# A change to a kernel

A Trainium2 kernel in raw Bass. Each change is traced through the code before it is run; then its result is given, and at the end why.

## The inputs

The reference program's inputs, by name, type and shape:

~~~text
L0_attn_x: float32 [1, 2048, 128]
L0_attn_ln1_w: float32 [128]
L0_attn_mu_r: float32 [128]
L0_attn_mu_k: float32 [128]
L0_attn_mu_v: float32 [128]
L0_attn_mu_w: float32 [128]
L0_attn_mu_g: float32 [128]
L0_attn_Wr: float32 [128, 128]
L0_attn_Wk: float32 [128, 128]
L0_attn_Wv: float32 [128, 128]
L0_attn_Wg: float32 [128, 128]
L0_attn_Wo: float32 [128, 128]
L0_attn_w0: float32 [128]
L0_attn_wA: float32 [128, 64]
L0_attn_wB: float32 [64, 128]
L0_attn_u: float32 [16, 8]
L0_attn_gn_w: float32 [16, 8]
L0_attn_gn_b: float32 [16, 8]
L0_attn_ln2_w: float32 [128]
L0_attn_ffn_w1: float32 [128, 512]
L0_attn_ffn_w2: float32 [512, 128]
L0_ffn_w_switch: float32 [128, 8]
L0_ffn_b_switch: float32 [8]
L0_ffn_w1: float32 [8, 128, 512]
L0_ffn_b1: float32 [8, 512]
L0_ffn_w2: float32 [8, 512, 128]
L0_ffn_b2: float32 [8, 128]
L0_c: float32 [1, 128]
L0_wmod: float32 [128, 768]
L1_attn_in_proj_w: float32 [512, 128]
L1_attn_conv_w: float32 [256, 1, 4]
L1_attn_conv_b: float32 [256]
L1_attn_x_proj_w: float32 [296, 256]
L1_attn_dt_proj_w: float32 [256, 8]
L1_attn_dt_proj_b: float32 [256]
L1_attn_A_log: float32 [256, 16]
L1_attn_D_param: float32 [256]
L1_attn_out_proj_w: float32 [128, 256]
L1_ffn_gate_w: float32 [16, 128]
L1_ffn_expert_bias: float32 [16]
L1_ffn_w_gate: float32 [16, 128, 128]
L1_ffn_w_up: float32 [16, 128, 128]
L1_ffn_w_down: float32 [16, 128, 128]
L1_ffn_shared_gate_w: float32 [128, 128]
L1_ffn_shared_up_w: float32 [128, 128]
L1_ffn_shared_down_w: float32 [128, 128]
L1_c: float32 [1, 128]
L1_wmod: float32 [128, 768]
~~~

## The kernel

This version passes the check below. Parts that the changes do not touch are left out, as marked.

~~~python
# ... lines 1 to 3 stand in the diff
P = 128
T = 2048
N = 512
NCH = T // N
WD_AT = 38600
ARENA_W = WD_AT + 3 * 17 * P
NT = T // P
H, DK = 16, 8
LORA = 64
F = 512
NF = F // P
E0 = 8
CAP = int(0.5 * T / E0)
EPS_LN, EPS_RMS, EPS_GN = 1e-5, 1e-6, 1e-5
GATE_FLOOR = 0.25
NS = 16
DI = 2
KC = 4
DTR = 8
E1, TOPK = 16, 8
# ... lines 24 to 45 stand in the diff
H_RING = 3
WD_PARTS, WD_STEP = 9, 6
SPLIT_AT = {18 + 4 * k: k for k in range(WD_PARTS)}
CARRY_TURNS = 2
# ... lines 50 to 52 left out
GATE_ACT = {2: ("gate", 0, 1), 3: ("gate", 1, 1), 4: ("gate", 0, 2), 6: ("gate", 1, 2), 8: ("gate", 0, 3), 10: ("gate", 1, 3),
# ... lines 54 to 57 left out
C_RING, DBU_RING, PR_RING, ST_RING = 4, 6, 2 * LAG, 8
ROUTE_SCALE = 2.826
# ... lines 60 to 67 left out
WC = {"in": 2 * DI * P, "xp": DI * (DI * P + 3 * 2 * NS + DTR), "dtp": DI * P, "out": DI * P, "gate": E1, "g_bias": NT // NCH * E1}
# ... lines 69 to 71 left out
def columns(widths):
    at, out = 0, {}
# ... lines 74 to 92 left out
def one(*steps):
    return [(s, 0) for s in steps]
def sequences():
    pe, act, dve, pool = [], [], [], []
    engines = {"pe": pe, "act": act, "dve": dve, "pool": pool}
    def add(to, *parts):
        for part in parts:
# ... lines 100 to 178 left out
    conv = lambda c, i: ([("xb1_scaled", i)] if c else []) + [(f"conv{c}_{j}", i) for j in range(KC - 1)]
# ... lines 180 to 185 left out
    add(act, [("sqE", 0)], ln_rs(0), [("sqE", 1)], ln_rs(1), xb_copy(0), [("sqE", 2)], ln_rs(2), xb_copy(1), [("sqE", 3)], ln_rs(3), one("a_exp"),
        xb_copy(2), u(0), xb_copy(3), z_silu(0), raw(0), u(1), [("gate0_tanh", 0)], raw(1), u(2), [("gate1_tanh", 0)], raw(2), u(3),
        [("bc_mid", 0)], sp(0), raw(3), [("bc_mid", 1)], sp(1), [("bc_mid", 2), ("bc_mid", 3)], sp(2), sp(3))
    add(dve, [("kept_x", 0), ("kept_x", 1)], sums(0), places(3), one("xb_zero"), [("kept_x", 2)], sums(1), norm_e(0), [("kept_x", 3)], sums(2), norm_e(1), sums(3), conv(0, 0), norm_e(2), conv(1, 0), norm_e(3),
        conv(0, 1), conv(1, 1), conv(0, 2), conv(1, 2), [("bc_r1", 0)], conv(0, 3), conv(1, 3), one("a_neg", "st_zero"), [("bc_r1", 1), ("bc_r1", 2), ("bc_r1", 3)],
# ... lines 191 to 198 stand in the diff
        mi, e = divmod(m, E1 + 1)
        if q < NQ:
            act += [(f"c_copy{n}", i), (f"dec{n}_0", i), (f"dec{n}_1", i)]
            pe += [(f"b{n}", i), (f"c{n}", i)]
            if q < LAG:
# ... lines 204 to 224 stand in the diff
        side_add("act", q)
# ... lines 226 to 233 stand in the diff
            act.append((f"h_hi{(m - 1) % (E1 + 1)}", (m - 1) // (E1 + 1)))
        if q + 1 < NQ:
            dve.append((f"dbu{(q + 1) % NS}", (q + 1) // NS))
        if q < NQ:
            dve += [(f"st{n}_0", i), (f"st{n}_1", i)]
            pool += [(f"sc{n}_0", i), (f"sc{n}_1", i)]
            if q in STEP_POOL:
                pool.append(STEP_POOL[q])
# ... lines 242 to 250 stand in the diff
            pool.append((f"h_lo{e}", mi))
            if mi and e == LAG_E + 1:
                dve.append(("x_out", mi - 1))
    dve.append(("x_out", NCH - 1))
    return {"pe": pe, "act": act, "dve": dve, "pool": pool}
SCALE_AT = NT - 5
# ... lines 257 to 264 stand in the diff
    f32r = mybir.dt.float32r
    ALU = mybir.AluOpType
    ACT = mybir.ActivationFunctionType
    AX = mybir.AxisListType.X
    SEQ = sequences()
    count = {step: (e, k + 1) for e, steps in SEQ.items() for k, step in enumerate(steps)}
    assert len(count) == sum(map(len, SEQ.values()))
# ... lines 272 to 275 left out
    wc_at, wc_n = columns(WC)
    ctx = ExitStack()
    with ctx:
        def sb(name, shape, dt=f32):
            return ctx.enter_context(nc.sbuf_tensor(name, shape, dt))
        def sem(name):
            return ctx.enter_context(nc.semaphore(name))
# ... lines 283 to 285 left out
        rows = nc.dram_tensor("weight_rows", (NCH * E1, N), f32, kind="Internal").ap()
# ... lines 287 to 294 left out
        def upto(step, i=0):
            engine, n = count[step, i]
            return finished[engine], n
        def done(step, i=0):
            engine, n = count[step, i]
            assert order[engine].pop(0) == (step, i), (step, i)
            return finished[engine], 1
# ... lines 302 to 307 left out
        X = sb("x", [P, T])
        vec = sb("vec", [P, len(VEC)])
        core = sb("core", [P, core_n])
        mod = sb("mod", [P, 12])
        mtmp = sb("mtmp", [P, 24])
        wC = sb("wC", [P, wc_n])
# ... lines 314 to 317 left out
        ABASE = sb("abase", [P, DI * NS])
# ... lines 319 to 324 left out
        ps = ctx.enter_context(nc.psum_tensor("ps", [P, 8 * N], f32))
        def col(name):
            k = VEC.index(name)
            return vec[:, k:k + 1]
        def area(at, n):
            return ARENA[:, at:at + n]
        def CORE_(name):
            a, w = core_at[name]
            return core[:, a:a + w]
        def C(name, part=slice(None)):
            a, w = cst_at[name]
            return cst[part, a:a + w]
        def W(name, part=slice(None)):
# ... lines 338 to 342 left out
        def WC_(name):
            a, w = wc_at[name]
            return wC[:, a:a + w]
        wd_flat = over_arena("wD", WD_AT, 3 * (E1 + 1) * P, f32r)
        SV = T + 1
        S = area(0, DK * SV).rearrange("p (v t) -> p v t", v=DK)
# ... lines 349 to 352 left out
        at = DK * SV
# ... lines 354 to 379 left out
        TB, HB, SLB, SCB = DEC, V, M2, K
        place_of = lambda i: PTS[(0, 1, 2, 0)[i]]
        HT = over_arena("h_turned", WD_AT, 2 * T, f32r).rearrange("p (s t) -> p s t", s=2)
        OH1 = over_arena("onehot", WD_AT + 2 * T, T, f32r).rearrange("p (s c) -> p s c", s=2)
        YB = over_arena("y", WD_AT, 2 * E0 * P, f32r).rearrange("p (s e m) -> p s e m", s=2, e=E0)
        Y32 = area(33000, 2 * P).rearrange("p (s m) -> p s m", s=2)
        at = DK * SV + 7 * T
        BUF = area(at, E0 * CAP)
        HS = area(at + 1024, 2 * N).rearrange("p (s f t) -> p s f t", s=2, f=NF)
# ... lines 389 to 401 left out
        at = wide_at
        U, Z, DTG, DU = (area(at + j * DI * T, DI * T).rearrange("p (c t) -> p c t", c=DI) for j in range(4))
# ... lines 404 to 413 left out
        PRC = ring(area(prc_at, PR_RING * N), PR_RING)
# ... lines 415 to 420 left out
        HD, TF = Z[:, 0, :], Z[:, 1, :]
        x_parts = over_arena("x_parts", wide_at, 2 * T, f32r).rearrange("p (s t) -> p s t", s=2)
        w_parts = [w.rearrange("p (k m) -> p k m", k=WM) for w in (over_arena("w_hi", whi_at, WM * P, f32r), wd_flat)]
        at = 16400 + 2 * DI * T
        HWP = over_arena("h_parts", at, 8 * N, f32r).rearrange("p (s r t) -> p s r t", s=2, r=4)
        at += DI * T
        HH, HW, SG = (ring(area(at + k * H_RING * N, n * N), n) for k, n in enumerate((H_RING, H_RING, 2)))
        assert at + (2 * H_RING + 2) * N <= wide_at + 4 * DI * T
# ... lines 429 to 440 stand in the diff
            return ps[0:rows, (4 * h + i) * N:(4 * h + i + 1) * N]
        def bank(b, lo=0, hi=P):
            return ps[lo:hi, b * N:(b + 1) * N]
        modcol = lambda layer, k: mod[:, 6 * layer + k:6 * layer + k + 1]
        SA, CA, GA, SB_, CB, GB = range(6)
        block = ctx.enter_context(nc.Block())
        def bcast(col2, e):
            return col2.unsqueeze(2).to_broadcast([P, col2.shape[1], e])
# ... lines 449 to 452 left out
        def _(sp):
# ... lines 454 to 504 left out
        def _(pe):
            mm = nc.tensor.matmul
# ... lines 507 to 520 left out
            for layer in range(2):
                for k in range(6):
                    j = 6 * layer + k
                    last = mm(ps[:, 7 * N + j:7 * N + j + 1], wmod[:, layer, k * P:(k + 1) * P],
# ... lines 525 to 542 left out
            for q in range(NR + LAG_R - 1):
                i, v = q // DK, ORDER[q % DK]
                if q < NR:
                    if q >= 4:
                        pe.wait_ge(*column("spread_copy{}" if kv_aside(q - 4) else "scan{}", q - 4))
                    for part, ready in enumerate(("v_hi", "v_lo")):
                        pe.wait_ge(*upto(ready, i))
                        last = mm(bank(4 + q % 4), spread_r[:, v * P:(v + 1) * P], ch(v_parts[:, part, :], i), start=(part == 0), stop=(part == 1))
# ... lines 551 to 601 left out
            for t in range(NT):
                pe.wait_ge(*upto("modD", t // 4))
                last = mm(ps[:, t * E0:(t + 1) * E0], HB[:, t * P:(t + 1) * P], CB_("w_switch"), start=True, stop=True)
# ... lines 605 to 607 left out
                nc.tensor.transpose(ps[:, 4 * N + t * P:4 * N + (t + 1) * P], HB[:, t * P:(t + 1) * P], CORE_("eye")).then_inc(*done("h_turn", t))
# ... lines 609 to 616 left out
            nc.tensor.transpose(bank(1, 0, NT)[:, 2 * P:3 * P], tiny(9), CORE_("eye")).then_inc(*done("slot_turn"))
            for t in range(NT):
                if t == SCALE_AT:
                    pe.wait_ge(*upto("r_scale"))
                    nc.tensor.transpose(bank(2, 0, NT)[:, 2 * P:3 * P], tiny(4), CORE_("eye")).then_inc(*done("scale_turn"))
                pe.wait_ge(*upto("onehot", t))
                pe.wait_ge(*upto("h_turned_lo", t // 4))
                for part in range(2):
                    for j in range(2):
                        last = mm(bank(3 * j), HT[:, part, t * P:(t + 1) * P], OH1[:, t % 2, j * N:(j + 1) * N],
# ... lines 627 to 631 left out
            def e_up(e):
                for f in range(NF):
                    last = mm(bank(6 + e % 2)[:, f * P:(f + 1) * P], w1B[:, e, f * P:(f + 1) * P], BUF[:, e * CAP:(e + 1) * CAP], start=True, stop=True)
# ... lines 635 to 638 left out
            for e in range(E0):
# ... lines 640 to 645 left out
                for f in range(NF):
                    last = mm(o, HS[:, e % 2, f, :], w2B[:, e, f, :], start=(f == 0), stop=(f == NF - 1))
# ... lines 648 to 651 left out
            def combine(i):
                for e in range(E0):
                    pe.wait_ge(*upto(f"place{e}", i))
                    for part in range(2):
                        last = mm(half(0, i), YB[:, part, e, :], place_of(i)[:, e, :], start=(e == 0 and part == 0), stop=(e == E0 - 1 and part == 1))
# ... lines 657 to 692 left out
            def x_proj(out, i, col0, rows, cs=range(DI)):
                for c in cs:
                    b = c * XPW + col0
                    last = mm(out, WC_("xp")[:, b:b + rows], ch(U[:, c, :], i), start=(c == 0), stop=(c == DI - 1))
# ... lines 697 to 724 left out
            def gates(q):
                for step, i in GATE_PE.get(q, ()):
                    if step[0] == "z":
                        c = int(step[1])
                        pe.wait_ge(*upto(f"gate{c}_tanh", NCH - 1))
                        if i != 2:
                            pe.wait_ge(*upto(f"z{c}_half", {3: 2, 1: 3}[i]))
                        a = wc_at["in"][0] + DI * P
                        mm(bank(2 + c), wC[:, a + c * P:a + (c + 1) * P], ch(HC, i), start=True, stop=True).then_inc(*done(step, i))
                        continue
                    c = int(step[4])
                    split = (f"gate{c}a", i) in halves
                    cs = range(DI) if not split else range(1) if step[-1] == "a" else range(1, DI)
                    if 0 in cs and i > 1:
                        pe.wait_ge(*upto(f"gate{c}_tanh", i - 1))
                    x_proj(bank(2 + c), i, c * P, P, cs).then_inc(*done(step, i))
# ... lines 741 to 754 stand in the diff
                    pe.wait_ge(*upto(f"gated_{c}", i))
# ... lines 756 to 788 stand in the diff
                        pe.wait_ge(*upto(*wait_lo))
                    r = mm(out, w_parts[wp][:, k, :], x[xp], start=start and (wp, xp) == (0, 0), stop=stop and last)
                return r
            def down(m):
                i, e = divmod(m, E1 + 1)
                if e == 0:
                    pe.wait_ge(*(upto("x_out", i - 2) if i >= 2 else upto("lnF", i + 2)))
# ... lines 796 to 804 stand in the diff
                if m == 0:
                    pe.wait_ge(*upto(f"dbu{NS - 1}", NCH - 1))
                elif m == 1:
# ... lines 808 to 816 stand in the diff
                if n == 0:
                    pe.wait_ge(*upto("bc_lo", i))
                for kind, b, last_use, row in ("b", 4, "dbu{}", n), ("c", 5, "c_copy{}", NS + n):
                    if q:
                        pe.wait_ge(*turn(last_use, q - 1))
                    mm(bank(b), sel[:, row, :], BC[:, i * N:(i + 1) * N], start=True, stop=True).then_inc(*done(f"{kind}{n}", i))
                if q >= LAG:
# ... lines 824 to 835 stand in the diff
        def _(act):
            A = nc.scalar.activation
            def square_of(step, src, dst, waits, i):
# ... lines 839 to 844 left out
            def rsqrt_of(k, h, buf, eps, waits, i):
                for w in waits:
                    act.wait_ge(*upto(w, i))
                A(ch(buf, i), half(h, i), ACT.Ln, bias=eps).then_inc(*done(f"ln{k}", i))
# ... lines 849 to 961 left out
            def e_relu(e):
# ... lines 963 to 965 left out
                for f in range(NF):
                    last = A(HS[:, e % 2, f, :], bank(6 + e % 2)[:, f * P:(f + 1) * P], ACT.Relu, bias=expert_b1(e, f))
# ... lines 968 to 1046 left out
            def sq_f(i):
                act.wait_ge(*upto("centreF", i))
                A(ch(TF, i), bank(2 * (i % 2) + 1), ACT.Square).then_inc(*done("sqF", i))
            def rs_f(i):
                if i in (0, NCH - 1):
                    nc.scalar.preload_act_table_set("natural_log_exp_and_others")
                act.wait_ge(*upto("varF", i))
                A(ch(TF, i), bank(2 * (i % 2)), ACT.Ln, bias=col("eps5")).then_inc(*done("lnF", i))
                act.wait_ge(*upto("lnF", i))
# ... lines 1056 to 1070 stand in the diff
                act.wait_ge(*upto(f"c{n}", i))
                if q >= C_RING:
                    act.wait_ge(*turn("sc{}_1", q - C_RING))
                A(CBR[:, q % C_RING, :], bank(5), ACT.Copy).then_inc(*done(f"c_copy{n}", i))
                for c in range(DI):
                    if q:
                        act.wait_ge(*turn(f"st{{}}_{c}", q - 1))
                    if n == 0:
                        act.wait_ge(*upto(f"dtg_{c}", i))
                    A(bank(6 + c), ch(DTG[:, c, :], i), ACT.Exp,
                      scale=ABASE[:, c * NS + n:c * NS + n + 1]).then_inc(*done(f"dec{n}_{c}", i))
            def split(k):
                act.wait_ge(wd_loaded[k], 16)
                A(w_parts[0][:, wd_part(k), :], raw_part(k), ACT.Copy).then_inc(*done("w_hi", k))
            def turned(i):
                act.wait_ge(*upto("g_turn", i))
# ... lines 1087 to 1102 stand in the diff
            nc.scalar.preload_act_table_set("silu_and_others")
            def h_hi(q):
                i, e = divmod(q, E1 + 1)
                act.wait_ge(*upto(f"hw{e}" if e < E1 else f"hh{e}", i))
                if q >= 4:
                    act.wait_ge(*expert("hd{}", q - 4))
                A(HWP[:, 0, q % 4, :], (HW if e < E1 else HH)[:, q % H_RING, :], ACT.Copy).then_inc(*done(f"h_hi{e}", i))
            for q in range(TURNS):
                i, e = divmod(q, E1 + 1)
                side_work(NQ + q)
                act.wait_ge(*upto(f"hg{e}", i))
# ... lines 1114 to 1117 left out
                    h_hi(q - 1)
            h_hi(TURNS - 1)
        @block.vector
# ... lines 1121 to 1130 stand in the diff
            nc.vector.reciprocal(mtmp[:, 0:2], mtmp[:, 2:4]).then_inc(*done("c_recip"))
            dve.wait_ge(*upto("c_recip"))
            tt(mtmp[:, 4:6], mtmp[:, 0:2], vec[:, VEC.index("c0"):VEC.index("c1") + 1], ALU.mult).then_inc(*done("c_silu"))
            dve.wait_ge(*upto("mod"))
            nc.vector.tensor_copy(mod[:], ps[:, 7 * N:7 * N + 12]).then_inc(*done("mod_copy"))
# ... lines 1136 to 1140 left out
            ts(m3[:, :, 1], m3[:, :, 1], 1.0, None, ALU.add).then_inc(*done("mod_ca"))
            ts(g3, m3[:, :, 2], 0.0, None, ALU.is_ge).then_inc(*done("mod_sign"))
            dve.wait_ge(*upto("mod_sign"))
            ts(s3, g3, 2.0, -1.0, ALU.mult, ALU.add).then_inc(*done("mod_sign2"))
# ... lines 1145 to 1294 left out
            def e_relu(e):
# ... lines 1296 to 1298 left out
                for f in range(NF):
                    last = ts(HS[:, e % 2, f, :], bank(6 + e % 2)[:, f * P:(f + 1) * P], expert_b1(e, f), 0.0, ALU.add, ALU.max)
# ... lines 1301 to 1375 left out
            for c in range(DI):
                dve.wait_ge(*upto(f"sp_{c}", 0))
                stt(ch(DTG[:, c, :], 0), ch(DTG[:, c, :], 0), 2.0, step_size(c, 0), ALU.add, ALU.mult).then_inc(*done(f"dtg_{c}", 0))
            def dbu(q):
                i, n = divmod(q, NS)
# ... lines 1381 to 1383 left out
                if q >= DBU_RING // DI:
                    dve.wait_ge(*turn("st{}_1", q - DBU_RING // DI))
                a = (DI * q) % DBU_RING
                tt(DBU[:, a:a + DI, :], bank(4).unsqueeze(1).to_broadcast([P, DI, N]), DU[:, :, i * N:(i + 1) * N],
                   ALU.mult).then_inc(*done(f"dbu{n}", i))
            def x_mamba(i):
                dve.wait_ge(*upto("m_out", i))
                stt(ch(X, i), bank(2 * (i % 2)), modcol(1, GA), ch(X, i), ALU.mult, ALU.add).then_inc(*done("x_mamba", i))
# ... lines 1392 to 1400 stand in the diff
                for c in range(DI):
                    k = 2 * n + c
                    dve.wait_ge(*upto(f"dec{n}_{c}", i))
# ... lines 1404 to 1406 left out
                    nc.vector.tensor_tensor_scan(ST[:, k % ST_RING, :], bank(6 + c), DBU[:, (2 * q + c) % DBU_RING, :], CARRY[:, k:k + 1],
                                                 ALU.mult, ALU.add).then_inc(*done(f"st{n}_{c}", i))
            def carried(q):
# ... lines 1410 to 1451 stand in the diff
                states(q)
# ... lines 1453 to 1458 stand in the diff
                k = q % 2
                side_work(NQ + q)
                dve.wait_ge(*upto(f"silu{e}", i))
                dve.wait_ge(*upto(f"hu{e}", i))
# ... lines 1463 to 1465 left out
                tt(HH[:, h, :], bank(6 + k), SG[:, k, :], ALU.mult).then_inc(*done(f"hh{e}", i))
                if e < E1:
                    dve.wait_ge(*upto(f"hh{e}", i))
                    r = i * E1 + e
                    dve.wait_ge(row_loaded[r % W_SLOTS], 16 * (r // W_SLOTS + 1))
                    tt(HW[:, h, :], ROW[r % W_SLOTS], HH[:, h, :], ALU.mult).then_inc(*done(f"hw{e}", i))
                if i and e == LAG_E + 1:
# ... lines 1473 to 1475 left out
        def _(pool):
# ... lines 1477 to 1521 left out
            def dtg(c, i):
                pool.wait_ge(*upto(f"gate{c}_two", i))
                mul(ch(DTG[:, c, :], i), ch(DTG[:, c, :], i), step_size(c, i)).then_inc(*done(f"dtg_{c}", i))
            def du(c, i):
# ... lines 1526 to 1528 left out
                mul(ch(DU[:, c, :], i), ch(U[:, c, :], i), step_size(c, i)).then_inc(*done(f"du_{c}", i))
            def z_full(c, i):
                pool.wait_ge(*upto(f"z{c}_one", i))
                mul(ch(Z[:, c, :], i), ch(Z[:, c, :], i), ZT[c, i]).then_inc(*done(f"z{c}_full", i))
            bc_lo(0)
            for c in range(DI):
                du(c, 0)
            for i in range(1, NCH):
# ... lines 1537 to 1544 stand in the diff
                    pool.wait_ge(*upto(f"st{n}_{c}", i))
                    pool.wait_ge(*upto(f"c_copy{n}", i))
                    if q >= LAG:
                        pool.wait_ge(*turn(f"y{{}}_{c}", q - LAG))
                    mul(PRC[:, (2 * q + c) % PR_RING, :], ST[:, (2 * q + c) % ST_RING, :], CBR[:, q % C_RING, :]).then_inc(*done(f"sc{n}_{c}", i))
            def x_lo(i):
                pool.wait_ge(*upto("x_hi", i))
                nc.gpsimd.tensor_tensor(ch(x_parts[:, 1, :], i), ch(HD, i), ch(x_parts[:, 0, :], i).bitcast(f32), ALU.subtract).then_inc(*done("x_lo", i))
            def split(k):
                pool.wait_ge(*upto("w_hi", k))
                nc.gpsimd.tensor_tensor(w_parts[1][:, wd_part(k), :], raw_part(k), w_parts[0][:, wd_part(k), :].bitcast(f32),
                                        ALU.subtract).then_inc(*done("w_lo", k))
            def carry(q):
# ... lines 1558 to 1567 stand in the diff
                times_c(q)
                if q in STEP_POOL:
                    name, i = STEP_POOL[q]
# ... lines 1571 to 1576 left out
                side_work(q)
            for q in range(TURNS):
                i, e = divmod(q, E1 + 1)
                side_work(NQ + q)
# ... lines 1581 to 1586 left out
def kernel(**inputs):
# ... lines 1588 to 1611 left out
    dtp = np.zeros((P, DI * P), np.float32)
    dtp[BC3:BC3 + DTR] = M["dt_proj_w"].T
    wc = {"in": M["in_proj_w"].T, "xp": xp, "dtp": dtp, "out": M["out_proj_w"].T.reshape(DI, P, P).transpose(1, 0, 2).reshape(P, -1),
          "gate": F1["gate_w"].T, "g_bias": np.broadcast_to(np.tile(F1["expert_bias"], NT // NCH), (P, NT // NCH * E1))}
    wC = np.concatenate([wc[n] for n in WC], 1)
# ... lines 1617 to 1619 left out
    for c in range(DI):
        part = slice(c * P, (c + 1) * P)
# ... lines 1622 to 1625 left out
    eye = np.eye(P, dtype=np.float32)
# ... lines 1627 to 1639 left out
    core = np.concatenate([c[n].astype(np.float32) for n in CORE], 1)
# ... lines 1641 to 1656 left out
    for name, v in arrays.items():
        arrays[name] = v = np.ascontiguousarray(v)
        aps.append(nc.dram_tensor(f"in_{name}", v.shape, mybir.dt.from_np(v.dtype), kind="ExternalInput").ap())
# ... lines 1660 to 1663 left out
~~~

## The check

Each version is built for the chip and then run in the instruction-level simulator with its race detector on. The run must end, and the outputs must be finite and agree with the reference within bounds. A version can fail by a data race, a semaphore race, a deadlock, NaN or inf, wrong values, a read of memory that it has not written, or a refusal by the build. The simulator fills memory that was never written with NaN and refuses most reads of bytes that still belong to an earlier tile.

## Change 1, to the kernel above

~~~diff
--- before.py
+++ after.py
@@ -1,3 +1,4 @@
+import itertools
 from contextlib import ExitStack
 import concourse.bass as bass
 from concourse import mybir
@@ -24,22 +25,34 @@
 NQ = NCH * NS
 TURNS = NCH * (E1 + 1)
 LAG = 4
-SIDE = {"pe": {9: ["m_out"], 11: ["centreF"], 13: ["varF"], 15: ["g_router"]},
-        "act": {11: ["sqF"], 12: ["lnF", "rsF"], 14: ["g_act", "x_hi"]},
-        "dve": {4: ["skip_0", "skip_1"], 8: ["x_mamba"], 12: ["normF", "modF"]},
-        "pool": {5: ["gated_0", "gated_1"], 15: ["x_lo"]}}
-LAST_SIDE = {"pe": {10: ["m_out"], 13: ["centreF"], 16: ["varF"], 19: ["g_router"]},
-             "act": {14: ["sqF"], 17: ["lnF", "rsF"], 20: ["g_act", "x_hi"]},
-             "dve": {4: ["skip_0", "skip_1"], 11: ["x_mamba"], 18: ["normF", "modF"]},
-             "pool": {5: ["gated_0", "gated_1"], 21: ["x_lo"]}}
-def side_steps(engine, q):
-    return [(list(table[engine]).index(q - (i + 1) * NS), i) for i in range(NCH)
-            for table in (SIDE if i < NCH - 1 else LAST_SIDE,) if q - (i + 1) * NS in table[engine]]
-def side_names(engine, k, i):
-    return list((SIDE if i < NCH - 1 else LAST_SIDE)[engine].values())[k]
-GATE_AT = {start + k: (i, k) for i, start in enumerate((34, NQ + 5, NQ + 10, NQ + 22)) for k in range(4)}
-TURN_AT = {48: 0, NQ + 11: 1, NQ + 16: 2, NQ + 29: 3}
-TURN_BANK = (2, 1, 1, 1)
+LAST = NCH - 1
+SIDE_STEPS = {"y_copy": ["y_copy_0", "y_copy_1"], "gated": ["gated_0", "gated_1"], "rsF": ["lnF", "rsF"], "diag": ["diag_0", "diag_1"], "turned": ["g_turned"]}
+def chain(engine, names, first=NS):
+    return [((i + 1) * first + at, name, i) for i in range(LAST) for at, name in names if (engine, name, i) not in (("pe", "g_router", 1), ("act", "g_act", 1))]
+def by_turn(*parts):
+    table = {}
+    for q, name, i in sorted(itertools.chain(*parts), key=lambda item: item[0]):
+        table.setdefault(q, []).append((name, i))
+    return table
+SIDE_AT = {
+    "pe": by_turn(chain("pe", [(6, "m_out"), (8, "centreF"), (10, "varF"), (13, "g_router")]),
+                  [(62, "g_router", 1), (47, "g_turn", 0), (NQ + 9, "g_turn", 1), (NQ + 15, "g_turn", 2), (NQ + 28, "g_turn", LAST)],
+                  [(NQ + 8, "m_out", LAST), (NQ + 11, "centreF", LAST), (NQ + 13, "varF", LAST), (NQ + 17, "g_router", LAST)]),
+    "act": by_turn([(1, "diag", 0)], chain("act", [(3, "y_copy"), (6, "gam"), (8, "sqF"), (10, "rsF"), (11, "modF"), (12, "x_hi"), (13, "g_act")]),
+                   [(63, "g_act", 1), (48, "turned", 0), (NQ + 10, "turned", 1), (NQ + 16, "turned", 2), (NQ + 29, "turned", LAST)],
+                   [(NQ + 11, "sqF", LAST), (NQ + 14, "rsF", LAST), (NQ + 16, "modF", LAST), (NQ + 18, "g_act", LAST), (NQ + 19, "x_hi", LAST)]),
+    "dve": by_turn(chain("dve", [(9, "normF")]), [(NQ + 5, "gated", LAST), (NQ + 9, "x_mamba", LAST), (NQ + 15, "normF", LAST)],
+                   [(start + k // pace, f"gating{k}", i) for i, (start, pace) in enumerate(((28, 1), (NQ + 1, 4), (NQ + 6, 1), (NQ + 20, 1))) for k in range(4)]),
+    "pool": by_turn(chain("pool", [(2, "gated"), (7, "x_mamba"), (12, "x_lo")]), [(NQ + 20, "x_lo", LAST)]),
+}
+def side_names(name, i):
+    if name.startswith("gating"):
+        return G_LAST if name[-1] == "0" and i == LAST else G_STEPS[int(name[-1])]
+    if name == "g_act" and i < LAST:
+        return ["g_act", "g_one"]
+    return SIDE_STEPS.get(name, [name])
+TURN_BANK = (2, 3, 1, 1)
+SCORES_AT = ((1, 0), (1, 232), (1, 0), (3, 0))
 TAKEN = -2.7182817e38
 LAG_E = 3
 W_SLOTS = 8
@@ -191,8 +204,11 @@
         [("dtg_0", 0), ("dtg_1", 0), ("dbu0", 0)])
     add(pool, each_chunk("x_moe"), [("bc_lo", 0), ("du_0", 0), ("du_1", 0), ("bc_lo", 1), ("bc_lo", 2), ("bc_lo", 3)])
     def side_add(engine, q):
-        for k, j in side_steps(engine, q):
-            engines[engine].extend((step, j) for step in side_names(engine, k, j))
+        for name, j in SIDE_AT[engine].get(q, ()):
+            engines[engine].extend((step, j) for step in side_names(name, j))
+    def y_names(q):
+        j, y = divmod(q - LAG, NS)
+        return ([(f"Du{c}", j) for c in range(DI)] if y == 0 else []) + [(f"y{y}_{c}", j) for c in range(DI)]
     for q in range(NQ + TURNS + LAG_E):
         i, n = divmod(q, NS)
         m = q - NQ
@@ -204,21 +220,18 @@
                 pe += GATE_PE.get(q, [])
         else:
             side_add("pe", q)
-            if q in TURN_AT:
-                pe.append(("g_turn", TURN_AT[q]))
-            if m < TURNS:
-                pe += [(f"hg{e}", mi), (f"hu{e}", mi)]
-        if LAG <= q < NQ + LAG:
-            y = (q - LAG) % NS
-            pe += [(f"y{y}_0", (q - LAG) // NS), (f"y{y}_1", (q - LAG) // NS)]
+            if 0 < m < TURNS:
+                pe += ([(f"hg{e}", mi)] if m > 1 else []) + [(f"hu{e}", mi)]
+        if m == 0:
+            pe += [("hg0", 0)] + y_names(q) + [("hg1", 0)] + y_names(q + 1) + [("hu0", 0)]
+        elif LAG <= q < NQ + LAG - 1:
+            pe += y_names(q + (m > 0))
         if m >= LAG_E:
             pe.append((f"hd{(m - LAG_E) % (E1 + 1)}", (m - LAG_E) // (E1 + 1)))
         if LAG <= q and q in GATE_PE:
             pe += GATE_PE[q]
         if q < NQ:
             side_add("pe", q)
-            if q in TURN_AT:
-                pe.append(("g_turn", TURN_AT[q]))
         if q in GATE_ACT:
             kind, c, j = GATE_ACT[q]
             act += [(f"gate{c}_tanh", j), (f"gate{c}_two", j)] if kind == "gate" else [(f"z{c}_tanh", j), (f"z{c}_half", j), (f"z{c}_one", j)]
@@ -226,8 +239,6 @@
         if q in SPLIT_AT:
             act.append(("w_hi", SPLIT_AT[q]))
             pool.append(("w_lo", SPLIT_AT[q]))
-        if q - 1 in TURN_AT:
-            act.append(("g_turned", TURN_AT[q - 1]))
         if 0 <= m < TURNS:
             act.append((f"silu{e}", mi))
         if 1 <= m <= TURNS:
@@ -242,9 +253,6 @@
             if n % CARRY_TURNS == CARRY_TURNS - 1:
                 pool.append((f"carry{n // CARRY_TURNS}", i))
         side_add("dve", q)
-        if q in GATE_AT:
-            j, part = GATE_AT[q]
-            dve += [(step, j) for step in G_STEPS[part] if step != "g_score" or j < NCH - 1]
         side_add("pool", q)
         if 0 <= m < TURNS:
             dve += [(f"hh{e}", mi)] + ([(f"hw{e}", mi)] if e < E1 else [])
@@ -257,8 +265,9 @@
 RELU_DVE = (3, 6)
 R_STEPS = ["r_logit", "r_max", "r_hit", "r_rank", "r_best", "r_oh", "r_shift", "r_base", "r_cum", "r_pos", "r_own", "r_place", "r_slot", "r_kept"]
 SCALE_STEPS = {3: "r_sum", 4: "r_recip", 5: "r_prob", 6: "r_pmax", 7: "r_precip", 8: "r_scale"}
-G_STEPS = [["g_one", "g_score"], ["g_sel"] + [f"g_top{t}" for t in range(NT // NCH)], [f"g_taken{t}" for t in range(NT // NCH)],
+G_STEPS = [["g_score"], ["g_sel"] + [f"g_top{t}" for t in range(NT // NCH)], [f"g_taken{t}" for t in range(NT // NCH)],
            ["g_pick", "g_total", "g_inv", "g_w"]]
+G_LAST = ["g_half"]
 def build(nc, X_in, vec_in, core_in, cst_in, wA_in, wmod_in, cstB_in, wB1_in, wB2_in, wC_in, sel_in, eyeb_in, wD_in, out):
     f32 = mybir.dt.float32
     bf16 = mybir.dt.bfloat16
@@ -429,12 +438,22 @@
         wd_part = lambda k: slice(k * WD_STEP, min((k + 1) * WD_STEP, WM))
         part_of = lambda k: k // WD_STEP
         raw_part = lambda k: WRAW[:, k % 2, 0:(wd_part(k).stop - wd_part(k).start) * P].rearrange("p (k m) -> p k m", m=P)
-        scores = lambda i, k: TF[:, i * N + k * 64:i * N + (k + 1) * 64]
+        DIAG = lambda c: wC[:, wc_at["dtp"][0] + c * P:wc_at["dtp"][0] + (c + 1) * P]
+        GAM = lambda i: ch(DTG[:, 0, :], i)
+        WEIGHT = lambda i: TF[:, i * N + 128:i * N + 192]
+        LEFT = lambda i: TF[:, i * N + 192:i * N + 256]
+        INVERSE = lambda i: TF[:, i * N + 256:i * N + 260]
+        SELECT = lambda i: TF[:, i * N + 320:i * N + 384]
         rings_at = wide_at + 4 * DI * T
         row_at = [raw_at + k * N for k in range(3)] + [rings_at + k * N for k in range(W_SLOTS - 3)]
         ROW = [area(a, N) for a in row_at]
         WT = [area(a, N)[0:E1] for a in (rings_at + (C_RING + DBU_RING) * N, prc_at, prc_at + N, prc_at + 2 * N)]
         hd_bank = lambda i: 2 * (i % 2)
+        def gate_bank(i, lo, hi):
+            b, at = SCORES_AT[i]
+            return ps[:, b * N + at + lo:b * N + at + hi]
+        def scores(i, k):
+            return gate_bank(i, 64 * k, 64 * (k + 1))
         def ch(buf, i, off=0):
             return buf[:, i * N + off:(i + 1) * N + off]
         def half(h, i, rows=P):
@@ -741,14 +760,19 @@
             def y_sum(q):
                 i, n = divmod(q, NS)
                 for c in range(DI):
+                    if n == 0 and i == 0:
+                        pe.wait_ge(*upto(f"diag_{c}"))
                     if n == 0 and i == 1:
                         pe.wait_ge(*upto(f"z{c}_half", 1))
-                    if n == 0 and i >= 2:
-                        pe.wait_ge(*upto("g_act", i - 2))
+                    if n == 0 and i == 2:
+                        pe.wait_ge(*upto("g_w", 0))
                     if n == 0 and i == 3:
-                        pe.wait_ge(*upto("g_turned", 0))
+                        pe.wait_ge(*(upto("normF", 1) if c else upto("g_turned", 0)))
+                    if n == 0:
+                        mm(bank(c + 2 * (i % 2)), DIAG(c), ch(U[:, c, :], i), start=True, stop=False).then_inc(*done(f"Du{c}", i))
+                for c in range(DI):
                     pe.wait_ge(*upto(f"sc{n}_{c}", i))
-                    mm(bank(c + 2 * (i % 2)), CORE_("eye"), PRC[:, (2 * q + c) % PR_RING, :], start=(n == 0), stop=(n == NS - 1)).then_inc(*done(f"y{n}_{c}", i))
+                    mm(bank(c + 2 * (i % 2)), CORE_("eye"), PRC[:, (2 * q + c) % PR_RING, :], start=False, stop=(n == NS - 1)).then_inc(*done(f"y{n}_{c}", i))
             def m_out(i):
                 a = wc_at["out"][0]
                 for c in range(DI):
@@ -756,33 +780,42 @@
                     last = mm(bank(2 * (i % 2)), wC[:, a + c * P:a + (c + 1) * P], ch(U[:, c, :], i), start=(c == 0), stop=(c == DI - 1))
                 last.then_inc(*done("m_out", i))
             def centre_f(i):
-                pe.wait_ge(*upto("x_mamba", i))
-                mm(bank(2 * (i % 2) + 1), CORE_("centre"), ch(X, i), start=True, stop=True).then_inc(*done("centreF", i))
+                b = bank(2 * (i % 2) + 1)
+                if i < LAST:
+                    pe.wait_ge(*upto("gam", i))
+                    mm(b, CORE_("centre"), ch(X, i), start=True, stop=False)
+                    mm(b, CORE_("centre"), GAM(i), start=False, stop=True).then_inc(*done("centreF", i))
+                else:
+                    pe.wait_ge(*upto("g_turned", 1))
+                    pe.wait_ge(*upto("x_mamba", i))
+                    mm(b, CORE_("centre"), ch(X, i), start=True, stop=True).then_inc(*done("centreF", i))
             def var_f(i):
                 pe.wait_ge(*upto("sqF", i))
                 mm(bank(2 * (i % 2)), CORE_("mean"), ch(TF, i), start=True, stop=True).then_inc(*done("varF", i))
             def g_router(i):
                 pe.wait_ge(*upto("modF", i))
+                if i == 1:
+                    pe.wait_ge(*upto("normF", 2))
                 for t in range(NT // NCH):
-                    last = mm(bank(2 * (i % 2) + 1)[:, t * E1:(t + 1) * E1], HD[:, (4 * i + t) * P:(4 * i + t + 1) * P], WC_("gate"), start=True, stop=True)
+                    last = mm(scores(i, 1)[:, t * E1:(t + 1) * E1], HD[:, (4 * i + t) * P:(4 * i + t + 1) * P], WC_("gate"), start=True, stop=True)
                 last.then_inc(*done("g_router", i))
             def g_turn(i):
                 pe.wait_ge(*upto("g_w", i))
                 if i == 0:
                     pe.wait_ge(*upto("lnF", 1))
                 elif i == 1:
-                    pe.wait_ge(*upto("g_act", 2))
+                    pe.wait_ge(*upto("gated_1", LAST))
+                elif i == 2:
+                    pe.wait_ge(*upto("g_w", 1))
                 else:
                     pe.wait_ge(*upto("g_turned", i - 1))
                 for t in range(NT // NCH):
-                    last = nc.tensor.transpose(bank(TURN_BANK[i], 0, E1)[:, t * P:(t + 1) * P], scores(i, 2)[:, t * E1:(t + 1) * E1], CORE_("eye"))
+                    last = nc.tensor.transpose(bank(TURN_BANK[i], 0, E1)[:, t * P:(t + 1) * P], WEIGHT(i)[:, t * E1:(t + 1) * E1], CORE_("eye"))
                 last.then_inc(*done("g_turn", i))
-            side = (m_out, centre_f, var_f, g_router)
+            side = {"m_out": m_out, "centreF": centre_f, "varF": var_f, "g_router": g_router, "g_turn": g_turn}
             def side_work(q):
-                for k, j in side_steps("pe", q):
-                    side[k](j)
-                if q in TURN_AT:
-                    g_turn(TURN_AT[q])
+                for name, j in SIDE_AT["pe"].get(q, ()):
+                    side[name](j)
             def product(out, k, x, wait_lo, start=True, stop=True):
                 for wp, xp, last in ((0, 0, False), (1, 0, False), (0, 1, True)):
                     if last and wait_lo:
@@ -796,9 +829,8 @@
                 pe.wait_ge(*upto(f"h_hi{e}", i))
                 product(bank(hd_bank(i)), 3 * e + 2, [HWP[:, p, m % 4, :] for p in range(2)], (f"h_lo{e}", i),
                         start=(e == 0), stop=(e == E1)).then_inc(*done(f"hd{e}", i))
-            def expert_turn(m):
+            def gate_product(m):
                 i, e = divmod(m, E1 + 1)
-                x = [ch(x_parts[:, p, :], i) for p in range(2)]
                 pe.wait_ge(*upto("x_lo", i))
                 if i == 0:
                     pe.wait_ge(*upto("w_lo", part_of(3 * e + 2)))
@@ -808,9 +840,11 @@
                     pe.wait_ge(*upto(f"c_copy{NS - 1}", NCH - 1))
                 else:
                     pe.wait_ge(*expert("silu{}", m - 2))
-                product(bank(4 + m % 2), 3 * e, x, None).then_inc(*done(f"hg{e}", i))
+                product(bank(4 + m % 2), 3 * e, [ch(x_parts[:, p, :], i) for p in range(2)], None).then_inc(*done(f"hg{e}", i))
+            def up_product(m):
+                i, e = divmod(m, E1 + 1)
                 pe.wait_ge(*(expert("hh{}", m - 2) if m >= 2 else upto(f"st{NS - 1}_{m}", NCH - 1)))
-                product(bank(6 + m % 2), 3 * e + 1, x, None).then_inc(*done(f"hu{e}", i))
+                product(bank(6 + m % 2), 3 * e + 1, [ch(x_parts[:, p, :], i) for p in range(2)], None).then_inc(*done(f"hu{e}", i))
             pe.wait_ge(*upto("sp_1", NCH - 1))
             for q in range(NQ):
                 i, n = divmod(q, NS)
@@ -824,12 +858,20 @@
                     y_sum(q - LAG)
                 gates(q)
                 side_work(q)
-            for m in range(TURNS + LAG_E):
+            side_work(NQ)
+            gate_product(0)
+            y_sum(NQ - LAG)
+            gate_product(1)
+            y_sum(NQ - LAG + 1)
+            up_product(0)
+            for m in range(1, TURNS + LAG_E):
                 side_work(NQ + m)
+                if 1 < m < TURNS:
+                    gate_product(m)
                 if m < TURNS:
-                    expert_turn(m)
-                if m < LAG:
-                    y_sum(NQ + m - LAG)
+                    up_product(m)
+                if m < LAG - 1:
+                    y_sum(NQ + m + 1 - LAG)
                 if m >= LAG_E:
                     down(m - LAG_E)
         @block.scalar
@@ -1056,15 +1098,30 @@
                 A(ch(TF, i), ch(TF, i), ACT.Exp, scale=-0.5).then_inc(*done("rsF", i))
                 if i == NCH - 1:
                     nc.scalar.preload_act_table_set("silu_and_others")
+            def diag(i):
+                for c in range(DI):
+                    A(DIAG(c), CORE_("eye"), ACT.Copy, scale=col(f"D{c}")).then_inc(*done(f"diag_{c}"))
+            def y_copy(i):
+                for c in range(DI):
+                    act.wait_ge(*upto(f"y{NS - 1}_{c}", i))
+                    A(ch(U[:, c, :], i), bank(c + 2 * (i % 2)), ACT.Copy).then_inc(*done(f"y_copy_{c}", i))
+            def gam(i):
+                act.wait_ge(*upto("m_out", i))
+                A(GAM(i), bank(2 * (i % 2)), ACT.Copy, scale=modcol(1, GA)).then_inc(*done("gam", i))
+            def mod_f(i):
+                act.wait_ge(*upto("normF", i))
+                A(ch(HD, i), ch(HD, i), ACT.Identity, scale=modcol(1, CB), bias=modcol(1, SB_)).then_inc(*done("modF", i))
             def g_act(i):
                 act.wait_ge(*upto("g_router", i))
-                w = NT // NCH * E1
-                if i < NCH - 1:
-                    A(scores(i, 0), bank(2 * (i % 2) + 1)[:, 0:w], ACT.Exp, scale=-1.0).then_inc(*done("g_act", i))
+                if i < LAST:
+                    A(scores(i, 0), scores(i, 1), ACT.Exp, scale=-1.0).then_inc(*done("g_act", i))
+                    act.wait_ge(*upto("g_act", i))
+                    A(scores(i, 1), scores(i, 0), ACT.Identity, bias=col("one")).then_inc(*done("g_one", i))
                 else:
-                    A(scores(i, 0), bank(2 * (i % 2) + 1)[:, 0:w], ACT.Tanh, scale=0.5).then_inc(*done("g_act", i))
+                    A(scores(i, 0), scores(i, 1), ACT.Tanh, scale=0.5).then_inc(*done("g_act", i))
+            def x_hi(i):
+                act.wait_ge(*upto("modF", i))
                 A(ch(x_parts[:, 0, :], i), ch(HD, i), ACT.Copy).then_inc(*done("x_hi", i))
-            side = (sq_f, rs_f, g_act)
             act.wait_ge(*upto("a_neg"))
             def decays(q):
                 i, n = divmod(q, NS)
@@ -1087,16 +1144,15 @@
                 if i:
                     act.wait_ge(*upto(f"y{NS - 1}_1", NCH - 1))
                 A(WT[i], bank(TURN_BANK[i], 0, E1), ACT.Copy).then_inc(*done("g_turned", i))
+            side = {"diag": diag, "y_copy": y_copy, "gam": gam, "sqF": sq_f, "rsF": rs_f, "modF": mod_f, "g_act": g_act, "x_hi": x_hi, "turned": turned}
             def side_work(q):
                 if q in GATE_ACT:
                     kind, c, i = GATE_ACT[q]
                     (gate_tanh if kind == "gate" else z_parts)(c, i)
-                for k, j in side_steps("act", q):
-                    side[k](j)
+                for name, j in SIDE_AT["act"].get(q, ()):
+                    side[name](j)
                 if q in SPLIT_AT:
                     split(SPLIT_AT[q])
-                if q - 1 in TURN_AT:
-                    turned(TURN_AT[q - 1])
             for q in range(NQ):
                 decays(q)
                 side_work(q)
@@ -1121,10 +1177,6 @@
         def _(dve):
             tt, ts, stt = nc.vector.tensor_tensor, nc.vector.tensor_scalar, nc.vector.scalar_tensor_tensor
             red = nc.vector.tensor_reduce
-            def skip(i):
-                for c in range(DI):
-                    dve.wait_ge(*upto(f"y{NS - 1}_{c}", i))
-                    stt(ch(U[:, c, :], i), ch(U[:, c, :], i), col(f"D{c}"), bank(c + 2 * (i % 2)), ALU.mult, ALU.add).then_inc(*done(f"skip_{c}", i))
             dve.wait_ge(*upto("c_exp"))
             ts(mtmp[:, 2:4], mtmp[:, 0:2], 1.0, None, ALU.add).then_inc(*done("c_one"))
             dve.wait_ge(*upto("c_one"))
@@ -1392,9 +1444,10 @@
             def norm_f(i):
                 dve.wait_ge(*upto("rsF", i))
                 tt(ch(HD, i), bank(2 * (i % 2) + 1), ch(TF, i), ALU.mult).then_inc(*done("normF", i))
-                dve.wait_ge(*upto("normF", i))
-                ts(ch(HD, i), ch(HD, i), modcol(1, CB), modcol(1, SB_), ALU.mult, ALU.add).then_inc(*done("modF", i))
-            side = (skip, x_mamba, norm_f)
+            def gated(i):
+                for c in range(DI):
+                    dve.wait_ge(*upto(f"y{NS - 1}_{c}", i))
+                    tt(ch(U[:, c, :], i), bank(c + 2 * (i % 2)), ch(Z[:, c, :], i), ALU.mult).then_inc(*done(f"gated_{c}", i))
             dbu(0)
             def states(q):
                 i, n = divmod(q, NS)
@@ -1410,42 +1463,39 @@
                 i, n = divmod(q, NS)
                 return upto(f"carry{n // CARRY_TURNS}", i)
             scores3 = lambda i, k: scores(i, k).rearrange("p (t e) -> p t e", e=E1)
-            best8 = lambda i: TF[:, i * N + 256:i * N + 288].rearrange("p (t k) -> p t k", k=8)
+            best8 = lambda i: TF[:, i * N + 264:i * N + 296].rearrange("p (t k) -> p t k", k=8)
             def gate_score(i):
-                dve.wait_ge(*upto("g_act", i))
-                if i < NCH - 1:
-                    ts(scores(i, 1), scores(i, 0), 1.0, None, ALU.add).then_inc(*done("g_one", i))
+                if i < LAST:
                     dve.wait_ge(*upto("g_one", i))
                     nc.vector.reciprocal(scores(i, 0), scores(i, 1)).then_inc(*done("g_score", i))
                 else:
-                    ts(scores(i, 0), scores(i, 0), 0.5, 0.5, ALU.mult, ALU.add).then_inc(*done("g_one", i))
+                    dve.wait_ge(*upto("g_act", i))
+                    ts(scores(i, 0), scores(i, 0), 0.5, 0.5, ALU.mult, ALU.add).then_inc(*done("g_half", i))
             def gate_top(i):
-                dve.wait_ge(*upto("g_score" if i < NCH - 1 else "g_one", i))
-                tt(scores(i, 2), scores(i, 0), WC_("g_bias"), ALU.add).then_inc(*done("g_sel", i))
+                dve.wait_ge(*upto("g_score" if i < LAST else "g_half", i))
+                tt(SELECT(i), scores(i, 0), WC_("g_bias"), ALU.add).then_inc(*done("g_sel", i))
                 dve.wait_ge(*upto("g_sel", i))
                 for t in range(NT // NCH):
-                    nc.vector.max(best8(i)[:, t, :], scores3(i, 2)[:, t, :]).then_inc(*done(f"g_top{t}", i))
+                    nc.vector.max(best8(i)[:, t, :], SELECT(i)[:, t * E1:(t + 1) * E1]).then_inc(*done(f"g_top{t}", i))
             def gate_taken(i):
                 for t in range(NT // NCH):
                     dve.wait_ge(*upto(f"g_top{t}", i))
-                    nc.vector.match_replace(scores3(i, 3)[:, t, :], best8(i)[:, t, :], scores3(i, 2)[:, t, :], TAKEN).then_inc(*done(f"g_taken{t}", i))
+                    nc.vector.match_replace(LEFT(i)[:, t * E1:(t + 1) * E1], best8(i)[:, t, :], SELECT(i)[:, t * E1:(t + 1) * E1], TAKEN).then_inc(*done(f"g_taken{t}", i))
             def gate_weight(i):
-                total, inverse = TF[:, i * N + 288:i * N + 292], TF[:, i * N + 292:i * N + 296]
+                total, inverse = gate_bank(i, 224, 228), INVERSE(i)
                 dve.wait_ge(*upto(f"g_taken{NT // NCH - 1}", i))
-                stt(scores(i, 1), scores(i, 3), TAKEN, scores(i, 0), ALU.is_equal, ALU.mult).then_inc(*done("g_pick", i))
+                stt(scores(i, 2), LEFT(i), TAKEN, scores(i, 0), ALU.is_equal, ALU.mult).then_inc(*done("g_pick", i))
                 dve.wait_ge(*upto("g_pick", i))
-                red(total, scores3(i, 1), AX, ALU.add).then_inc(*done("g_total", i))
+                red(total, scores3(i, 2), AX, ALU.add).then_inc(*done("g_total", i))
                 dve.wait_ge(*upto("g_total", i))
                 nc.vector.reciprocal(inverse, total).then_inc(*done("g_inv", i))
                 dve.wait_ge(*upto("g_inv", i))
-                stt(scores3(i, 2), scores3(i, 1), ROUTE_SCALE, bcast(inverse, E1), ALU.mult, ALU.mult).then_inc(*done("g_w", i))
-            gating = (gate_score, gate_top, gate_taken, gate_weight)
+                stt(WEIGHT(i).rearrange("p (t e) -> p t e", e=E1), scores3(i, 2), ROUTE_SCALE, bcast(inverse, E1), ALU.mult, ALU.mult).then_inc(*done("g_w", i))
+            side = {"normF": norm_f, "gated": gated, "x_mamba": x_mamba,
+                    "gating0": gate_score, "gating1": gate_top, "gating2": gate_taken, "gating3": gate_weight}
             def side_work(q):
-                for k, j in side_steps("dve", q):
-                    side[k](j)
-                if q in GATE_AT:
-                    i, part = GATE_AT[q]
-                    gating[part](i)
+                for name, j in SIDE_AT["dve"].get(q, ()):
+                    side[name](j)
             for q in range(NQ):
                 if q + 1 < NQ:
                     dbu(q + 1)
@@ -1453,6 +1503,7 @@
                 side_work(q)
             def x_out(i):
                 dve.wait_ge(*upto(f"hd{E1}", i))
+                dve.wait_ge(*upto("x_mamba", i))
                 stt(ch(X, i), bank(hd_bank(i)), modcol(1, GB), ch(X, i), ALU.mult, ALU.add).then_inc(*done("x_out", i))
             for q in range(TURNS):
                 i, e = divmod(q, E1 + 1)
@@ -1537,8 +1588,11 @@
                 bc_lo(i)
             def gated(i):
                 for c in range(DI):
-                    pool.wait_ge(*upto(f"skip_{c}", i))
+                    pool.wait_ge(*upto(f"y_copy_{c}", i))
                     mul(ch(U[:, c, :], i), ch(U[:, c, :], i), ch(Z[:, c, :], i)).then_inc(*done(f"gated_{c}", i))
+            def x_mamba(i):
+                pool.wait_ge(*upto("centreF", i))
+                nc.gpsimd.tensor_tensor(ch(X, i), GAM(i), ch(X, i), ALU.add).then_inc(*done("x_mamba", i))
             def times_c(q):
                 i, n = divmod(q, NS)
                 for c in range(DI):
@@ -1558,10 +1612,10 @@
                 i, n = divmod(q, NS)
                 k, w = 2 * (n + 1 - CARRY_TURNS), 2 * CARRY_TURNS
                 nc.gpsimd.tensor_copy(CARRY[:, k:k + w], ST[:, k % ST_RING:k % ST_RING + w, N - 1]).then_inc(*done(f"carry{n // CARRY_TURNS}", i))
-            side = (gated, x_lo)
+            side = {"gated": gated, "x_mamba": x_mamba, "x_lo": x_lo}
             def side_work(q):
-                for k, j in side_steps("pool", q):
-                    side[k](j)
+                for name, j in SIDE_AT["pool"].get(q, ()):
+                    side[name](j)
             for q in range(NQ):
                 if q in SPLIT_AT:
                     split(SPLIT_AT[q])
~~~

### Trace

1. Diff, in order.
- Constants: `SIDE_AT` replaces the side tables; `TURN_BANK = (2, 3, 1, 1)`; `SCORES_AT` puts the router scores in PSUM banks 1, 1, 1, 3.
- `sequences`: the new order for PE, ACT, DVE and Pool; `G_STEPS` and `G_LAST`.
- Buffers: `DIAG` over the `dtp` columns of `wC`, `GAM` over `DTG[:, 0]`, and `WEIGHT`, `LEFT`, `INVERSE`, `SELECT` in `TF`.
- PE: the `Du` matmul opens each y group; `centre_f` takes two matmuls; `g_router` and `g_turn` change banks; the first expert turns are interleaved with the last y sums.
- ACT gains `diag`, `y_copy`, `gam`, `mod_f`, `g_one`. DVE loses `skip` and `modF`, and gates in PSUM. Pool gains `x_mamba`.

2. Does the code follow the declared order? At m=0 the list holds hg0, y60, hg1, y61, hu0; the code runs `gate_product(0)`, `y_sum(60)`, `gate_product(1)`, `y_sum(61)`, `up_product(0)`. At m=1 both give hu1, y62; at m=2 both give hg2, hu2, y63; at m=3 `m < LAG - 1` ends the sums and hd0 begins. `Du0, Du1, y0_0, y0_1` matches the two loops. `g_half` replaces `g_score` for the last chunk in both places. On ACT both sides take GATE_ACT, side work, then split. The orders agree.

3. `DIAG`: ACT overwrites `dtp` at turn 1. The last `sp` work comes before the main loop in ACT's sequence, and PE also waits `sp_1` of the last chunk there. `upto(f"diag_{c}")` precedes the first Du at PE turn 4. The printed gate products use `xp` and the z products use `in`, so none of them reads the overwritten columns.

4. Y banks. Chunk 0 uses 0 and 1, chunk 1 uses 2 and 3, and so on.
- At q=4 PE has passed `dbu3`, `c_copy3` and `diag`, which follow the earlier DVE and ACT readers of banks 0 and 1.
- At q=20 it waits `z{c}_half` for banks 2 and 3.
- At q=36 it waits `g_w` 0, the end of gating in bank 1, which also follows `lnF` 0 on bank 0.
- At q=52 bank 2 waits `g_turned` 0 and bank 3 waits `normF` 1.
- Only Du has start=True, and its clear stays within its own bank. Each group accumulates alone.

5. `GAM(i)` after `m_out`: decays of chunk i have been read, through dec, st, sc, y and m_out. PE waits `gam`; Pool's `x_mamba` waits `centreF`, so X and GAM are complete and PE has read the old X. `x_out` gains `upto("x_mamba", i)`. HWP appears to lie over DTG; could `h_hi(2)` overwrite GAM(2) before Pool reads it? hu0 follows y60 and y61, which wait sc60 and sc61, later on Pool than x_mamba(2) at turn 55. That ordering covers the reuse.

6. In-place U: `y_copy` waits y15, so all Du and y work is finished; Pool's `gated` waits `y_copy`; `m_out` waits `gated`. For the last chunk DVE reads the banks and Z directly. Its y15 wait carries sc15, hence Pool's earlier `z_full` writes. The removed skip wait has a replacement on both paths.

7. Could Pool block at turn 18 on `y_copy(0)`, which ACT runs at turn 19? ACT's turn 19 needs c19, sc15 and st18; PE's y15 at turn 19 needs sc15. None needs sc19. At 23 Pool waits centreF at PE turn 24, which needs sc20. At DVE turn 25, `normF` waits ACT's rsF at 26, which needs st25 and dbu26, both issued earlier. At DVE turn 28, `g_one` at ACT 29 needs st28, already issued. The tail: y63 at m=2, DVE gated at NQ+5, m_out at NQ+8, g_turn 1 at NQ+9, turned at NQ+10, centreF at NQ+11, then sqF and varF. No cycle appears in the printed lines.

8. Operands. `g_pick` reads LEFT in SBUF and scores in PSUM; `g_w` reads scores in PSUM and INVERSE in SBUF; `g_sel` reads scores and `WC_`. Each has one PSUM tensor input, the limit that the Trainium skill's page "PSUM — Partial Sum Buffer" sets. PSUM writes are fp32, and Pool touches only SBUF. Scores at column 232 end at 460, inside bank 1, and clear of 0 to 228. TF ranges 128-192, 192-256, 256-260, 264-296, 320-384 are disjoint. `col("one")` needs a name in VEC, whose list is left out. Copy with a per-partition scale matches what the skill says ACTIVATE takes.

9. Bank 1 late: PE writes router 2 at turn 61 and router 1 at turn 62; ACT runs g_act and g_one of chunk 2 at turn 61 in the same bank. Is router 1 ordered after them? It waits modF 1 and normF 2. PE's turn 62 adds dbu61, c_copy61 and sc58; c_copy61 precedes g_act 2 on ACT. Nothing orders the pair. The columns are disjoint (296-360 against 0-128), so no bytes clash, but the skill warns that the same bank and quadrant in one cycle collides.

10. How near in time? After dbu61 and c_copy61 PE still runs b62, c62 and two y58 fp32 matmuls. ACT meanwhile waits for st60, then runs dec61 and the two short score operations on 64 columns. ACT most likely ends first, with a modest margin. A checker that demands an ordering by bank would report it; one that looks at bytes or actual overlap would not.

11. Other bank users: DVE gating of chunk 1 waits g_one 1, after all ACT work in bank 1. g_turn 2 waits g_w 1 and g_w 2; g_turn 3 waits g_turned 2. g_turn 1 in bank 3 waits the last `gated_1`, and centreF of the last chunk waits g_turned 1. hd in banks 0 and 2 waits lnF 2 and lnF 3. These are guarded.

12. Weighing: the order, values and byte reuse hold. The only open place is the unordered bank-1 sharing of router 1 with g_act 2, whose bytes are disjoint and whose timing probably separates them. The riskiest byte reuse, GAM under HWP, is closed by `pe.wait_ge(*upto(f"sc{n}_{c}", i))`. The forecast leans to a pass, with a bank conflict as the main alternative.

Verdict before the run: it passes the check (chance of passing: 62 in 100).

### Result

The version failed with a data race.

~~~text
PsumBankConflict: PSUM bank conflict (core 0): Activation READ(ps) and the earlier PE WRITE(ps) both use PSUM bank 1, partitions 0-31, and nothing orders them: the earlier instruction is PE instruction #835 and engine Activation is only synchronized with PE instructions through #827.
Prior Instruction I-1813 :  PE Matmult out=[dt.float32@ps_set+856:[[4096, 128], [1, 16]]] in=[dt.float32@wC_set+1744:[[1824, 128], [1, 16]], dt.float32@arena_set+21392:[[38600, 128], [1, 128]]] start_tensor_calc=True stop_tensor_calc=True tile_size=(128, 128) tile_position=(0, 0)  update:S[pe_done]++1
Current Instruction I-3916 : ACT Activation wait:S[pe_done]>=553 out=[dt.float32@ps_set+512:[[4096, 128], [1, 64]]] in=[dt.float32@ps_set+576:[[4096, 128], [1, 64]], 0, -1, 0] func=ActivationFunctionType.Exp  update:S[act_done]++1
~~~

## Trying a fix

Step 9 found this pair: PE #835 is the fourth matmul of `g_router(1)`, writing `ps` column 856 in bank 1, and the Activation is `g_act` 2, on columns 512 and 576. Router 1 needs a wait for `g_one` 2, ACT's last bank-1 access for chunk 2.

~~~diff
--- before.py
+++ after.py
@@ -797,4 +797,5 @@
                 if i == 1:
                     pe.wait_ge(*upto("normF", 2))
+                    pe.wait_ge(*upto("g_one", 2))
                 for t in range(NT // NCH):
                     last = mm(scores(i, 1)[:, t * E1:(t + 1) * E1], HD[:, (4 * i + t) * P:(4 * i + t + 1) * P], WC_("gate"), start=True, stop=True)
~~~

PE now writes router 1 only after both chunk 2 score operations have finished in bank 1. The new risk is a cycle: PE waits at turn 62 for ACT's turn 61, which needs `st60` and router 2; their PE inputs are issued earlier, so none appears. `g_act` 1 and DVE's gating already wait behind router 1. A second bank conflict in the tail, hidden by this one, remains the main doubt. Chance of passing: 80 in 100.

The patched version passed the check.

The run confirms that `upto("g_one", 2)` supplies the missing order, without deadlock; the patched version was not run on a chip. It cures the fault. The statement above the patch that `g_one` 2 is "ACT's last bank-1 access for chunk 2" is false: `turned(2)` reads bank 1 later, since `TURN_BANK[2]` is 1. Router 1 gives up its overlap with chunk 2's score steps. A wait for `g_router` 1 before `g_act` 2 looks possible too, unproven.

## Why change 1 failed

The rule, from the message and the Trainium skill's PSUM page: two engines' accesses to one PSUM bank and quadrant must be ordered, even on disjoint columns. Before the change router 1 wrote bank 3 and the scores were kept in SBUF, so routers 1 and 2 did not share a bank.

A chip is exposed too: the page reports `PSUM_COLLISION` for overlapping TensorE writes and ScalarE reads there. Whether these two overlap was not run.

The trace in hindsight. The forecast was wrong. Step 9 found the pair, the columns and the missing order. Step 10 then set it aside: "ACT most likely ends first, with a modest margin", and left open whether the checker demands an ordering by bank or looks at bytes or actual overlap. The message contradicts the first, since the PE write came earlier in that run, and settles the second: its complaint is that "nothing orders them". The printed code already showed that time could not settle it: `c62` waits for `c_copy61`, but `dec61` on ACT still waits for `st60`, so PE may run ahead to router 1 while ACT stands before `g_act` 2. Step 12 repeated the error by counting "whose bytes are disjoint and whose timing probably separates them" in favour of a pass. Step 11's guards concerned other pairs, and its phrase "after all ACT work in bank 1" is false: `turned(2)` and `turned(3)` read bank 1 later on ACT. Their transposes wait for `g_w` 2 and `g_w` 3, so this slip did not cause the failure. The patched version passed with that one order added.

To carry over. When a change brings new accesses into a PSUM bank that another engine uses, look for a semaphore path between every two engines' accesses to that bank and quadrant. Neither disjoint columns nor a likely time margin replaces that path.
